# A change to a kernel

A Trainium2 kernel in Tile for eight cores. Each change is traced through the code before it is run; then its result is given, and at the end why.

## The kernel

This version passes the check below.

~~~python
import math
import numpy as np
import concourse.bass as bass
import concourse.tile as tile
from concourse import mybir
from concourse.libnrt import (
    PhysicalAddress,
    get_dma_mask_from_physical,
    logical_to_physical_core_id,
)
_N_CORES = 8
BF = mybir.dt.bfloat16
F32 = mybir.dt.float32
ACT = mybir.ActivationFunctionType
ALU = mybir.AluOpType
EPS = 1e-5
G = 32
def input_shard_spec():
    w = ("core_a", "core_b", "hbm")
    spec = {"L0_attn_x": (w, None, None)}
    for k in ("w1", "w2"):
        spec["L0_ffn_%s_w" % k] = (w, None)
        spec["L0_ffn_%s_s" % k] = (w,)
    for k in ("h1", "h2"):
        spec["L0_ffn_%s_w" % k] = (("core_a", "core_b"), "hbm")
        spec["L0_ffn_%s_s" % k] = (("core_a", "core_b"),)
    return spec
def _buckets():
    n = -(np.arange(G)[None, :] - np.arange(G)[:, None])
    ret = (n < 0) * 16
    a = np.abs(n)
    large = 8 + (a >= 12) * 1 + (a >= 16) * 1 + (a >= 23) * 1
    return ret + np.where(a < 8, a, large)
def _consts():
    import ml_dtypes
    eye = np.eye(128)
    cen = np.eye(128) - 1.0 / 128
    b = _buckets()
    R = np.zeros((128, 8, 32))
    L = np.zeros((128, 8, 32))
    for m in range(8):
        for jj in range(4):
            j = 4 * m + jj
            for i in range(32):
                R[jj * 32 + b[i, j], m, i] = 1
            L[jj * 32 : (jj + 1) * 32, m, j] = 1
    return np.concatenate(
        [eye, cen, R.reshape(128, 256), L.reshape(128, 256)], axis=1
    ).astype(ml_dtypes.bfloat16)
K1, C1 = 0.703952253, 2.38924456
MAGIC = 0x5F1FFFF9
def kernel(tc: tile.TileContext, ins: dict, outs: list) -> None:
    nc = tc.nc
    P = 128
    out = outs[0]
    cst = nc.inline_tensor(_consts(), name="cst")
    V, S, T, GP = nc.vector, nc.scalar, nc.tensor, nc.gpsimd
    from contextlib import ExitStack
    with ExitStack() as es:
        cp = es.enter_context(tc.tile_pool(name="const", bufs=1))
        wk = es.enter_context(tc.tile_pool(name="work", bufs=2))
        ps = es.enter_context(tc.psum_pool(name="ps", bufs=4))
        pl = es.enter_context(tc.psum_pool(name="pl", bufs=2))
        def bank(dt=F32, name="b"):
            return ps.tile([P, 512 if dt == F32 else 1024], dt, name=name, tag="m")
        x = cp.tile([P, 2, 2, P], BF, name="x")
        xsrc = ins["L0_attn_x"][:, :, :].rearrange("c (p t) d -> c p t d", t=2)
        rows = cp.tile([16, P], BF, name="rows")
        rows2 = cp.tile([5, P], BF, name="rows2")
        cs = cp.tile([P, 768], BF, name="cs")
        eye, cen = cs[:, 0:128], cs[:, 128:256]
        wqk = cp.tile([P, P], BF, name="wqk")
        wh = cp.tile([P, 512], BF, name="wh")
        bh = cp.tile([1, 512], BF, name="bh")
        wo = cp.tile([P, 2, P], BF, name="wo")
        w12 = cp.tile([P, P], BF, name="w12")
        h12 = cp.tile([P, 2, 256], BF, name="h12")
        s12 = cp.tile([P, 3], BF, name="s12")
        w3 = cp.tile([P, 512], BF, name="w3")
        def vec(name):
            a = ins[name]
            return a[:, :] if len(a.shape) == 2 else a[:].rearrange("(k d) -> k d", d=P)
        LNG, LNB, BQK, GA, BE = 0, 1, 2, 3, 7
        BO, S3, EMB = 0, 1, 2
        nc.sync.dma_start(out=x[:, 0], in_=xsrc[0])
        nc.scalar.dma_start(out=rows[LNG : LNG + 1, :], in_=vec("L0_attn_ln_g"))
        nc.sync.dma_start(out=rows[LNB : LNB + 1, :], in_=vec("L0_attn_ln_b"))
        nc.scalar.dma_start(out=cs[:], in_=cst[:, :])
        nc.sync.dma_start(out=x[:, 1], in_=xsrc[1])
        nc.sync.dma_start(out=wqk[:], in_=ins["L0_attn_W_qk"][:, :])
        nc.sync.dma_start(out=wh[:], in_=ins["L0_attn_W_h"][:, :])
        for q, k in ((0, "w1"), (1, "w2")):
            nc.sync.dma_start(out=w12[64 * q : 64 * q + 64, :], in_=ins["L0_ffn_%s_w" % k][:, :])
        for q, k in ((0, "h1"), (1, "h2")):
            nc.sync.dma_start(out=h12[:, q, :], in_=ins["L0_ffn_%s_w" % k][:, :])
        nc.sync.dma_start(out=wo[:], in_=ins["L0_attn_W_out"][:, :].rearrange("(k p) d -> p k d", p=P))
        nc.sync.dma_start(out=w3[:], in_=ins["L0_ffn_w3_w"][:, :])
        GP.dma_start(out=rows[BQK : BQK + 1, :], in_=vec("L0_attn_b_qk"))
        GP.dma_start(out=rows[GA : GA + 4, :], in_=vec("L0_attn_os_gamma"))
        GP.dma_start(out=rows[BE : BE + 4, :], in_=vec("L0_attn_os_beta"))
        nc.scalar.dma_start(out=bh[:], in_=ins["L0_attn_b_h"][:].rearrange("(o d) -> o d", o=1))
        for dst, k in ((s12[0:64, 0:1], "w1"), (s12[64:128, 0:1], "w2"), (s12[:, 1:2], "h1"), (s12[:, 2:3], "h2")):
            (GP if k[0] == "h" else nc.scalar).dma_start(
                out=dst, in_=ins["L0_ffn_%s_s" % k][:].rearrange("(d o) -> d o", o=1)
            )
        GP.dma_start(out=rows2[BO : BO + 1, :], in_=vec("L0_attn_b_out"))
        GP.dma_start(out=rows2[S3 : S3 + 1, :], in_=vec("L0_ffn_w3_s"))
        emb = ins["L0_attn_rel_emb"][:, :].rearrange("b o -> o b")
        for q in range(4):
            nc.sync.dma_start(out=rows2[EMB : EMB + 1, 32 * q : 32 * q + 32], in_=emb)
        ones = cp.tile([1, 256], BF, name="ones")
        V.memset(ones[:], 1.0)
        biasT = cp.tile([P, P], BF, name="biasT")
        V.memset(biasT[:], -1e30)
        warm = cp.tile([1, 1], BF, name="warm")
        S.activation(warm[:], ones[:, 0:1], ACT.Silu)
        def rsqrt(v, tag):
            shp = list(v.shape)
            y0 = wk.tile(shp, F32, name="y0" + tag)
            t = wk.tile(shp, F32, name="t" + tag)
            w = wk.tile(shp, F32, name="w" + tag)
            r = wk.tile(shp, F32, name="r" + tag)
            V.tensor_scalar(
                y0[:].bitcast(mybir.dt.int32), v[:].bitcast(mybir.dt.int32), -0.5, float(MAGIC), ALU.mult, ALU.add
            )
            V.tensor_tensor(t[:], v[:], y0[:], ALU.mult)
            V.tensor_tensor(t[:], t[:], y0[:], ALU.mult)
            V.scalar_tensor_tensor(w[:], t[:], -C1, y0[:], ALU.add, ALU.mult)
            V.tensor_tensor(t[:], v[:], w[:], ALU.mult)
            V.scalar_tensor_tensor(t[:], t[:], 0.5 * K1 ** 3, w[:], ALU.mult, ALU.mult)
            V.scalar_tensor_tensor(r[:], t[:], -1.5 * K1, w[:], ALU.add, ALU.mult)
            return r
        st_ = {}
        def ln0(c):
            d = st_[c] = {}
            xt = x[:, c]
            st = wk.tile([P, 2, 6], F32, name="st")
            mv = wk.tile([P, 2, 2], F32, name="mv")
            for t in range(2):
                V.bn_stats(st[:, t, :], xt[:, t, :])
                V.bn_aggr(mv[:, t, :], st[:, t, :])
            va = wk.tile([P, 4], F32, name="va")
            V.tensor_scalar(va[:, 2:4], mv[:, :, 1], 1.0 + EPS, EPS * EPS, ALU.mult, ALU.add)
            V.tensor_scalar(va[:, 0:2], mv[:, :, 1], EPS, None, ALU.add)
            rr = rsqrt(va, "0")
            n = wk.tile([P, 2, P], BF, name="n")
            xp = wk.tile([P, 2, P], BF, name="xp")
            np_ = bank(BF, "np_")[:, 0:256].rearrange("p (t q) -> p t q", t=2)
            for t in range(2):
                V.tensor_scalar(
                    n[:, t, :], xt[:, t, :], mv[:, t, 0:1], rr[:, 2 + t : 3 + t], ALU.subtract, ALU.mult
                )
                T.transpose(np_[:, t, :], n[:, t, :], eye)
            for t in range(2):
                GP.tensor_scalar(
                    xp[:, t, :], xt[:, t, :], mv[:, t, 0:1], rr[:, t : t + 1], ALU.subtract, ALU.mult
                )
            d.update(mv=mv, xp=xp, np_=np_)
        def nt(c):
            d = st_[c]
            nT = wk.tile([P, 256], BF, name="nT")
            V.tensor_scalar(
                nT[:].rearrange("p (q t) -> p t q", t=2), d["np_"], cols[:, LNG : LNG + 1], cols[:, LNB : LNB + 1],
                ALU.mult, ALU.add,
            )
            d["nT"] = nT
        def proj(c):
            d = st_[c]
            nT = d["nT"]
            qp = bank(F32, "qp")[:, 0:256]
            T.matmul(qp, lhsT=wqk[:], rhs=nT[:], start=True, stop=True)
            qk = wk.tile([P, 256], BF, name="qk")
            S.activation(qk[:], qp, ACT.Silu, bias=cols[:, BQK : BQK + 1])
            vp = bank(F32, "vp")[:].rearrange("p (t e) -> p t e", t=2)
            for t in range(2):
                T.matmul(vp[:, t, :], lhsT=ones[:, :128], rhs=bh[:, 0:256], start=True, stop=False)
                T.matmul(vp[:, t, :], lhsT=nT[:, 128 * t : 128 * t + 128], rhs=wh[:, 0:256], start=False, stop=True)
            v = wk.tile([P, 2, 256], BF, name="v")
            S.activation(v[:], vp, ACT.Silu)
            gp = bank(F32, "gp")[:].rearrange("p (t e) -> p t e", t=2)
            for e in range(2):
                es_ = slice(256 + 128 * e, 384 + 128 * e)
                T.matmul(gp[:, e, :], lhsT=bh[:, es_], rhs=ones[:], start=True, stop=False)
                T.matmul(gp[:, e, :], lhsT=wh[:, es_], rhs=nT[:], start=False, stop=True)
            gate = wk.tile([P, 2, 256], BF, name="gate")
            S.activation(gate[:], gp, ACT.Silu)
            hd = wk.tile([P, 4, 256], BF, name="hd")
            for h in (3, 1, 2, 0):
                V.tensor_scalar(
                    hd[:, h, :], qk[:], hc[:, 0, h : h + 1], hc[:, 1, h : h + 1], ALU.mult, ALU.add
                )
            d.update(v=v, gate=gate, hd=hd)
        def scores(c):
            d = st_[c]
            hd = d["hd"]
            lp = bank(F32, "lp")[:].rearrange("p (t e) -> p t e", t=2)
            for t in range(2):
                T.matmul(lp[:, t, :], lhsT=hd[:, 3, 128 * t : 128 * t + 128], rhs=hd[:, 1, :], start=True, stop=True)
            sl = wk.tile([P, 2, 256], BF, name="sl")
            S.activation(sl[:], lp, ACT.Copy)
            sp = bank(F32, "sp")[:, 0:256].rearrange("p (t e) -> p t e", t=2)
            for t in range(2):
                ts_ = slice(128 * t, 128 * t + 128)
                T.matmul(sp[:, t, :], lhsT=eye, rhs=biasT[:], start=True, stop=False)
                T.matmul(sp[:, t, :], lhsT=hd[:, 2, ts_], rhs=hd[:, 0, ts_], start=False, stop=True)
            rl = wk.tile([P, 2, P], BF, name="rl")
            S.activation(rl[:], sp, ACT.Relu)
            at_ = wk.tile([P, 2, P], BF, name="at_")
            V.tensor_tensor(at_[:], rl[:], rl[:], ALU.mult)
            d.update(sl=sl, at=at_)
        def attn(c):
            d = st_[c]
            v, sl, at_ = d["v"], d["sl"], d["at"]
            op = bank(F32, "op")[:].rearrange("p (t e) -> p t e", t=2)
            for e in range(2):
                es_ = slice(128 * e, 128 * e + 128)
                for t in range(2):
                    T.matmul(op[:, e, :], lhsT=v[:, t, es_], rhs=sl[:, t, :], start=(t == 0), stop=False)
                for t in range(2):
                    ts_ = slice(128 * t, 128 * t + 128)
                    T.matmul(op[:, e, ts_], lhsT=v[:, t, es_], rhs=at_[:, t, :], start=False, stop=(t == 1))
            gT = wk.tile([P, 2, 256], BF, name="gT")
            V.tensor_tensor(gT[:], op, d["gate"][:], ALU.mult)
            yp = bank(F32, "yp")[:, 0:256]
            T.matmul(yp, lhsT=eye, rhs=d["xp"][:].rearrange("p t d -> p (t d)"), start=True, stop=False)
            T.matmul(yp, lhsT=ones[:, :128], rhs=bor[:].rearrange("p t d -> p (t d)"), start=False, stop=False)
            yp = yp.rearrange("p (t d) -> p t d", t=2)
            gv = gT[:].rearrange("p e (q t) -> p e t q", t=2)
            for t in range(2):
                for e in range(2):
                    T.matmul(
                        yp[:, t, :], lhsT=gv[:, e, t, :], rhs=woc[:, e, :], start=False, stop=(t == 1 and e == 1)
                    )
            d["yp"] = yp
        RS = 1.0 / math.sqrt(P)
        def rms(src, tag, bias=None):
            sq = wk.tile([P, 2, P], BF, name="sq" + tag)
            ss = wk.tile([P, 2], F32, name="ss" + tag)
            for t in range(2):
                kw = {"bias": bias[:, t : t + 1]} if bias is not None else {}
                S.activation(sq[:, t, :], src[:, t, :], ACT.Square, scale=RS, accum_out=ss[:, t : t + 1], **kw)
            vv = wk.tile([P, 2], F32, name="vv" + tag)
            V.tensor_scalar(vv[:], ss[:], EPS, None, ALU.add)
            return rsqrt(vv, tag)
        def mid(c):
            d = st_[c]
            yp, mv = d["yp"], d["mv"]
            nm = wk.tile([P, 2], F32, name="nm")
            V.tensor_scalar(nm[:], mv[:, :, 0], -RS, None, ALU.mult)
            r1 = rms(yp, "1")
            x1 = wk.tile([P, 2, P], F32, name="x1")
            for t in range(2):
                V.scalar_tensor_tensor(x1[:, t, :], yp[:, t, :], r1[:, t : t + 1], x[:, c, t, :], ALU.mult, ALU.add)
            r2 = rms(x1, "2", nm)
            z = wk.tile([P, 2, P], BF, name="z")
            zp = bank(BF, "zp")[:, 0:256]
            for t in range(2):
                V.tensor_scalar(
                    z[:, t, :], x1[:, t, :], mv[:, t, 0:1], r2[:, t : t + 1], ALU.subtract, ALU.mult
                )
                T.transpose(zp[:, 128 * t : 128 * t + 128], z[:, t, :], eye)
            zT = wk.tile([P, 256], BF, name="zT")
            V.tensor_copy(zT[:], zp)
            d.update(x1=x1, zT=zT)
        def wglu(q, k):
            return evw[:].rearrange("p r (o h) -> p h (r o)", h=2)[:, q, 128 * k : 128 * k + 128]
        def whid(li, i, k):
            return evh[li][:, 2 * k + i // 2, 128 * (i % 2) : 128 * (i % 2) + 128]
        def glu(c):
            d = st_[c]
            zT = d["zT"]
            sa = wk.tile([P, 4, 256], BF, name="sa")
            u0 = wk.tile([P, 4, 256], BF, name="u0")
            ap_ = pl.tile([P, 4, 256], F32, name="ap_", tag="l")
            bp_ = pl.tile([P, 4, 256], F32, name="bp_", tag="l")
            for k2 in range(0, 4, 2):
                for k in (k2, k2 + 1):
                    T.matmul(ap_[:, k, :], lhsT=wglu(0, k), rhs=zT[:], start=True, stop=True)
                for k in (k2, k2 + 1):
                    T.matmul(bp_[:, k, :], lhsT=wglu(1, k), rhs=zT[:], start=True, stop=True)
            for k in range(0, 4, 2):
                S.activation(sa[:, k : k + 2, :], ap_[:, k : k + 2, :], ACT.Silu)
                V.tensor_tensor(u0[:, k : k + 2, :], bp_[:, k : k + 2, :], sa[:, k : k + 2, :], ALU.mult)
            d["u"] = u0
        def hid(c, li):
            d = st_[c]
            prev = d["u"]
            hp = pl.tile([P, 4, 256], F32, name="hp", tag="l")
            u = wk.tile([P, 4, 256], BF, name="u%d" % (li + 1))
            for k2 in range(0, 4, 2):
                for k in (k2, k2 + 1):
                    for i in range(4):
                        T.matmul(
                            hp[:, k, :], lhsT=whid(li, i, k), rhs=prev[:, i, :],
                            start=(i == 0), stop=(i == 3),
                        )
                S.activation(u[:, k2 : k2 + 2, :], hp[:, k2 : k2 + 2, :], ACT.Gelu)
            d["u"] = u
        def last(c):
            d = st_[c]
            prev = d["u"]
            fp = bank(F32, "fp")[:, 0:256].rearrange("p (t d) -> p t d", t=2)
            for t in range(2):
                for i in range(4):
                    T.matmul(
                        fp[:, t, :], lhsT=prev[:, i, 128 * t : 128 * t + 128], rhs=w3T[:, i, :],
                        start=(i == 0), stop=(i == 3),
                    )
            r3 = rms(fp, "3")
            ob = cp.tile([P, 2, P], BF, name="ob%d" % c)
            for t in range(2):
                V.scalar_tensor_tensor(
                    ob[:, t, :], fp[:, t, :], r3[:, t : t + 1], d["x1"][:, t, :], ALU.mult, ALU.add
                )
            d["ob"] = ob
        ln0(0)
        rp = bank(BF, "rp")[:, 0:16]
        T.transpose(rp[:, :11], rows[:11, :], cs[:11, :11])
        cols = cp.tile([P, 16], F32, name="cols")
        V.tensor_copy(cols[:, :11], rp[:, :11])
        hc = cp.tile([P, 2, 4], F32, name="hc")
        for w, base in ((0, GA), (1, BE)):
            V.tensor_scalar(hc[:, w, 0:1], cols[:, base : base + 1], 1.0 / G, None, ALU.mult)
            V.tensor_scalar(hc[:, w, 1:2], cols[:, base + 1 : base + 2], 1.0 / 256, None, ALU.mult)
            V.tensor_copy(hc[:, w, 2:4], cols[:, base + 2 : base + 4])
        nt(0)
        proj(0)
        ln0(1)
        rp2 = bank(BF, "rp2")[:, 0:16]
        T.transpose(rp2[:, :3], rows2[:3, :], cs[:3, :3])
        cols2 = cp.tile([P, 4], F32, name="cols2")
        V.tensor_copy(cols2[:, :3], rp2[:, :3])
        re = cp.tile([P, 8, 32], BF, name="re")
        V.tensor_scalar(
            re[:], cs[:, 256:512].rearrange("p (m i) -> p m i", m=8), cols2[:, EMB : EMB + 1], None, ALU.mult
        )
        bp = bank(F32, "bp")[:, 0:32]
        for m in range(8):
            T.matmul(
                bp[:32, :], lhsT=cs[:, 512 + 32 * m : 544 + 32 * m], rhs=re[:, m, :], start=(m == 0), stop=(m == 7)
            )
        for q in range(4):
            V.tensor_scalar(
                biasT[32 * q : 32 * q + 32, 32 * q : 32 * q + 32], bp[:32, :], math.sqrt(128.0), None, ALU.mult
            )
        sf = cp.tile([P, 3], F32, name="sf")
        V.tensor_copy(sf[:], s12[:])
        w12s = cp.tile([P, P], BF, name="w12s")
        V.tensor_scalar(w12s[:], w12[:], sf[:, 0:1], None, ALU.mult)
        h12s = cp.tile([P, 2, 256], BF, name="h12s")
        for q in range(2):
            V.tensor_scalar(h12s[:, q, :], h12[:, q, :], sf[:, 1 + q : 2 + q], None, ALU.mult)
        wt = bank(BF, "wt")[:, 0:640]
        T.transpose(wt[:, 0:128], w12s[:], eye)
        for i in range(4):
            T.transpose(wt[:, 128 + 128 * i : 256 + 128 * i], h12s[:, i // 2, 128 * (i % 2) : 128 * (i % 2) + 128], eye)
        mine = cp.tile([P, 640], BF, name="mine")
        V.tensor_copy(
            mine[:, 0:128].rearrange("p (o h) -> p h o", h=2), wt[:, 0:128].rearrange("p (h o) -> p h o", h=2)
        )
        V.tensor_copy(mine[:, 128:640], wt[:, 128:640])
        evw = cp.tile([P, 8, 128], BF, name="evw")
        evh = [cp.tile([P, 8, 256], BF, name="evh%d" % i) for i in range(2)]
        evs = (evw, evh[0], evh[1])
        with tc.collective(replica_groups=[list(range(8))], shared_outs=[e[:] for e in evs], sems=3) as cc:
            cuts = ((0, 128), (128, 384), (384, 640))
            incs = []
            for i, (a, b) in enumerate(cuts):
                incs.append(
                    cc.remote_dma_broadcast_einops(
                        evs[i][:], mine[:, a:b], remote_sem=cc.sems[i], repeat="R p f -> S p R f"
                    )
                )
            for i in range(3):
                cc.wait_inc(cc.sems[i], incs[i], acquire=[evs[i][:]])
        scores(0)
        nt(1)
        proj(1)
        wos = cp.tile([P, 2], F32, name="wos")
        V.tensor_reduce(wos[:], wo[:], mybir.AxisListType.X, ALU.add)
        V.tensor_scalar(wos[:], wos[:], 1.0 / P, None, ALU.mult)
        woc = cp.tile([P, 2, P], BF, name="woc")
        for k in range(2):
            V.tensor_scalar(woc[:, k, :], wo[:, k, :], wos[:, k : k + 1], None, ALU.subtract)
        bob = cp.tile([P, 1], BF, name="bob")
        V.tensor_copy(bob[:], cols2[:, BO : BO + 1])
        bop = bank(F32, "bop")[:, 0:128]
        T.matmul(bop[:1, :], lhsT=bob[:], rhs=cen, start=True, stop=True)
        bor = cp.tile([1, 2, P], BF, name="bor")
        for k in range(2):
            V.tensor_copy(bor[:, k, :], bop[:1, :])
        c3 = cp.tile([P, P], BF, name="c3")
        w3T = cp.tile([P, 4, P], BF, name="w3T")
        def w3prep():
            V.tensor_scalar(c3[:], cen, cols2[:, S3 : S3 + 1], None, ALU.mult)
            wp = bank(F32, "wp")[:].rearrange("p (k o) -> p k o", k=4)
            for k in range(4):
                T.matmul(wp[:, k, :], lhsT=w3[:, 128 * k : 128 * k + 128], rhs=c3[:], start=True, stop=True)
            S.activation(w3T[:], wp, ACT.Copy)
        attn(0)
        mid(0)
        scores(1)
        glu(0)
        attn(1)
        w3prep()
        mid(1)
        glu(1)
        hid(0, 0)
        hid(1, 0)
        hid(0, 1)
        hid(1, 1)
        last(0)
        last(1)
        obs = [st_[0]["ob"], st_[1]["ob"]]
        land = cp.tile([P, 2, 8, 256], BF, name="land")
        orow = out[:, :, :].rearrange("(r c) (p t) d -> c p r (t d)", c=2, t=2)
        with tc.collective(
            replica_groups=[list(range(8))], shared_outs=[land[:]], sems=2
        ) as cc:
            for arm in tc.SwitchCoreId([mybir.EngineType.Pool, mybir.EngineType.SP], n=256):
                rank = arm.logical % 8
                node = arm.node_id_4
                root = logical_to_physical_core_id(arm.logical - rank, node, trn_type="TRN2")
                me = arm.pa.phys
                if rank == 0:
                    cc.wait_entry_barrier(synchronizes=[land[:]])
                    for c in range(2):
                        nc.sync.dma_start(
                            out=orow[c][:, 0], in_=obs[c][:].rearrange("p t d -> p (t d)")
                        )
                        inc = 0
                        for r in range(1, 8):
                            ph = logical_to_physical_core_id(arm.logical + r, node, trn_type="TRN2")
                            inc += bin(get_dma_mask_from_physical(ph, root)).count("1")
                        cc.wait_inc(cc.sems[c], inc, acquire=[land[:, c]])
                        nc.sync.dma_start(out=orow[c][:, 1:8], in_=land[:, c, 1:8, :])
                else:
                    pa = PhysicalAddress.from_phys(root, node_id=node)
                    for c in range(2):
                        cc.remote_dma(
                            land[:, c, rank, :],
                            obs[c][:].rearrange("p t d -> p (t d)"),
                            remote_sem=cc.sems[c],
                            pid=pa.pnc,
                            routing_id=pa.rid,
                            dma_engine_mask=get_dma_mask_from_physical(me, root),
                        )
~~~

## The check

Each version is built for the chip and then run in the instruction-level simulator with its race detector on. The run must end, and the outputs must be finite and agree with the reference within bounds. A version can fail by a data race, a semaphore race, a deadlock, NaN or inf, wrong values, a read of memory that it has not written, or a refusal by the build. The simulator fills memory that was never written with NaN and refuses most reads of bytes that still belong to an earlier tile. Tile gives a tile its slot at its first write; tiles of one tag take their slots in the order in which the code first writes them, while other ready work may be reordered; a deadlock over slots is found when the kernel is built.

## Change 1, to the kernel above

~~~diff
--- before.py
+++ after.py
@@ -59,8 +59,7 @@
     with ExitStack() as es:
         cp = es.enter_context(tc.tile_pool(name="const", bufs=1))
         wk = es.enter_context(tc.tile_pool(name="work", bufs=2))
-        ps = es.enter_context(tc.psum_pool(name="ps", bufs=4))
-        pl = es.enter_context(tc.psum_pool(name="pl", bufs=2))
+        ps = es.enter_context(tc.psum_pool(name="ps", bufs=8))
         def bank(dt=F32, name="b"):
             return ps.tile([P, 512 if dt == F32 else 1024], dt, name=name, tag="m")
         x = cp.tile([P, 2, 2, P], BF, name="x")
@@ -71,7 +70,15 @@
         eye, cen = cs[:, 0:128], cs[:, 128:256]
         wqk = cp.tile([P, P], BF, name="wqk")
         wh = cp.tile([P, 512], BF, name="wh")
-        bh = cp.tile([1, 512], BF, name="bh")
+        bh = cp.tile([P, 512], BF, name="bh")
+        ones = cp.tile([P, 256], BF, name="ones")
+        V.memset(ones[:], 0.0)
+        V.memset(ones[0:1, :], 1.0)
+        V.memset(bh[:], 0.0)
+        biasT = cp.tile([P, P], BF, name="biasT")
+        V.memset(biasT[:], -1e30)
+        warm = cp.tile([1, 1], BF, name="warm")
+        S.activation(warm[:], ones[0:1, 0:1], ACT.Silu)
         wo = cp.tile([P, 2, P], BF, name="wo")
         w12 = cp.tile([P, P], BF, name="w12")
         h12 = cp.tile([P, 2, 256], BF, name="h12")
@@ -82,53 +89,41 @@
             return a[:, :] if len(a.shape) == 2 else a[:].rearrange("(k d) -> k d", d=P)
         LNG, LNB, BQK, GA, BE = 0, 1, 2, 3, 7
         BO, S3, EMB = 0, 1, 2
-        nc.sync.dma_start(out=x[:, 0], in_=xsrc[0])
-        nc.scalar.dma_start(out=rows[LNG : LNG + 1, :], in_=vec("L0_attn_ln_g"))
-        nc.sync.dma_start(out=rows[LNB : LNB + 1, :], in_=vec("L0_attn_ln_b"))
-        nc.scalar.dma_start(out=cs[:], in_=cst[:, :])
-        nc.sync.dma_start(out=x[:, 1], in_=xsrc[1])
-        nc.sync.dma_start(out=wqk[:], in_=ins["L0_attn_W_qk"][:, :])
-        nc.sync.dma_start(out=wh[:], in_=ins["L0_attn_W_h"][:, :])
+        def ld(dst, src):
+            nc.sync.dma_start(out=dst, in_=src)
+        ld(x[:, 0], xsrc[0])
+        ld(cs[:, 0:256], cst[:, 0:256])
+        ld(rows[LNG : LNG + 1, :], vec("L0_attn_ln_g"))
+        ld(rows[LNB : LNB + 1, :], vec("L0_attn_ln_b"))
+        ld(rows[BQK : BQK + 1, :], vec("L0_attn_b_qk"))
+        ld(wqk[:], ins["L0_attn_W_qk"][:, :])
+        ld(x[:, 1], xsrc[1])
+        ld(wh[:], ins["L0_attn_W_h"][:, :])
+        ld(bh[0:1, :], ins["L0_attn_b_h"][:].rearrange("(o d) -> o d", o=1))
         for q, k in ((0, "w1"), (1, "w2")):
-            nc.sync.dma_start(out=w12[64 * q : 64 * q + 64, :], in_=ins["L0_ffn_%s_w" % k][:, :])
+            ld(w12[64 * q : 64 * q + 64, :], ins["L0_ffn_%s_w" % k][:, :])
+        ld(cs[:, 256:768], cst[:, 256:768])
         for q, k in ((0, "h1"), (1, "h2")):
-            nc.sync.dma_start(out=h12[:, q, :], in_=ins["L0_ffn_%s_w" % k][:, :])
-        nc.sync.dma_start(out=wo[:], in_=ins["L0_attn_W_out"][:, :].rearrange("(k p) d -> p k d", p=P))
-        nc.sync.dma_start(out=w3[:], in_=ins["L0_ffn_w3_w"][:, :])
-        GP.dma_start(out=rows[BQK : BQK + 1, :], in_=vec("L0_attn_b_qk"))
+            ld(h12[:, q, :], ins["L0_ffn_%s_w" % k][:, :])
+        ld(wo[:], ins["L0_attn_W_out"][:, :].rearrange("(k p) d -> p k d", p=P))
+        ld(w3[:], ins["L0_ffn_w3_w"][:, :])
         GP.dma_start(out=rows[GA : GA + 4, :], in_=vec("L0_attn_os_gamma"))
         GP.dma_start(out=rows[BE : BE + 4, :], in_=vec("L0_attn_os_beta"))
-        nc.scalar.dma_start(out=bh[:], in_=ins["L0_attn_b_h"][:].rearrange("(o d) -> o d", o=1))
+        GP.dma_start(
+            out=rows2[EMB : EMB + 1, :].rearrange("o (q b) -> o q b", q=4),
+            in_=ins["L0_attn_rel_emb"][:, :].rearrange("b o -> o b").unsqueeze(1).broadcast_to([1, 4, 32]),
+        )
         for dst, k in ((s12[0:64, 0:1], "w1"), (s12[64:128, 0:1], "w2"), (s12[:, 1:2], "h1"), (s12[:, 2:3], "h2")):
-            (GP if k[0] == "h" else nc.scalar).dma_start(
-                out=dst, in_=ins["L0_ffn_%s_s" % k][:].rearrange("(d o) -> d o", o=1)
-            )
+            GP.dma_start(out=dst, in_=ins["L0_ffn_%s_s" % k][:].rearrange("(d o) -> d o", o=1))
         GP.dma_start(out=rows2[BO : BO + 1, :], in_=vec("L0_attn_b_out"))
         GP.dma_start(out=rows2[S3 : S3 + 1, :], in_=vec("L0_ffn_w3_s"))
-        emb = ins["L0_attn_rel_emb"][:, :].rearrange("b o -> o b")
-        for q in range(4):
-            nc.sync.dma_start(out=rows2[EMB : EMB + 1, 32 * q : 32 * q + 32], in_=emb)
-        ones = cp.tile([1, 256], BF, name="ones")
-        V.memset(ones[:], 1.0)
-        biasT = cp.tile([P, P], BF, name="biasT")
-        V.memset(biasT[:], -1e30)
-        warm = cp.tile([1, 1], BF, name="warm")
-        S.activation(warm[:], ones[:, 0:1], ACT.Silu)
-        def rsqrt(v, tag):
-            shp = list(v.shape)
-            y0 = wk.tile(shp, F32, name="y0" + tag)
-            t = wk.tile(shp, F32, name="t" + tag)
-            w = wk.tile(shp, F32, name="w" + tag)
-            r = wk.tile(shp, F32, name="r" + tag)
-            V.tensor_scalar(
-                y0[:].bitcast(mybir.dt.int32), v[:].bitcast(mybir.dt.int32), -0.5, float(MAGIC), ALU.mult, ALU.add
-            )
-            V.tensor_tensor(t[:], v[:], y0[:], ALU.mult)
-            V.tensor_tensor(t[:], t[:], y0[:], ALU.mult)
-            V.scalar_tensor_tensor(w[:], t[:], -C1, y0[:], ALU.add, ALU.mult)
-            V.tensor_tensor(t[:], v[:], w[:], ALU.mult)
-            V.scalar_tensor_tensor(t[:], t[:], 0.5 * K1 ** 3, w[:], ALU.mult, ALU.mult)
-            V.scalar_tensor_tensor(r[:], t[:], -1.5 * K1, w[:], ALU.add, ALU.mult)
+        pk = {}
+        for p in (-0.5, 0.5):
+            pk[p] = cp.tile([P, 2], F32, name="pk%d" % (p > 0))
+            V.memset(pk[p][:], p)
+        def power(src, p, tag):
+            r = wk.tile(list(src.shape), F32, name="pw" + tag)
+            GP.tensor_tensor(r[:], src, pk[p][:], ALU.pow)
             return r
         st_ = {}
         def ln0(c):
@@ -139,23 +134,28 @@
             for t in range(2):
                 V.bn_stats(st[:, t, :], xt[:, t, :])
                 V.bn_aggr(mv[:, t, :], st[:, t, :])
-            va = wk.tile([P, 4], F32, name="va")
-            V.tensor_scalar(va[:, 2:4], mv[:, :, 1], 1.0 + EPS, EPS * EPS, ALU.mult, ALU.add)
-            V.tensor_scalar(va[:, 0:2], mv[:, :, 1], EPS, None, ALU.add)
-            rr = rsqrt(va, "0")
+            vb = wk.tile([P, 2], F32, name="vb")
+            V.tensor_scalar(vb[:], mv[:, :, 1], EPS * EPS / (1.0 + EPS), None, ALU.add)
+            r12 = power(vb[:], -0.5, "a")
+            ve = wk.tile([P, 2], F32, name="ve")
+            V.tensor_scalar(ve[:], mv[:, :, 1], EPS, None, ALU.add)
+            nm = wk.tile([P, 2], F32, name="nm")
+            V.tensor_scalar(nm[:], mv[:, :, 0], -1.0, None, ALU.mult)
+            xc = wk.tile([P, 2, P], F32, name="xc")
+            for t in range(2):
+                S.activation(xc[:, t, :], xt[:, t, :], ACT.Identity, bias=nm[:, t : t + 1])
             n = wk.tile([P, 2, P], BF, name="n")
             xp = wk.tile([P, 2, P], BF, name="xp")
             np_ = bank(BF, "np_")[:, 0:256].rearrange("p (t q) -> p t q", t=2)
             for t in range(2):
                 V.tensor_scalar(
-                    n[:, t, :], xt[:, t, :], mv[:, t, 0:1], rr[:, 2 + t : 3 + t], ALU.subtract, ALU.mult
+                    n[:, t, :], xt[:, t, :], mv[:, t, 0:1], r12[:, t : t + 1], ALU.subtract, ALU.mult
                 )
                 T.transpose(np_[:, t, :], n[:, t, :], eye)
-            for t in range(2):
-                GP.tensor_scalar(
-                    xp[:, t, :], xt[:, t, :], mv[:, t, 0:1], rr[:, t : t + 1], ALU.subtract, ALU.mult
-                )
-            d.update(mv=mv, xp=xp, np_=np_)
+            r11 = power(ve[:], -0.5, "b")
+            for t in range(2):
+                S.activation(xp[:, t, :], xc[:, t, :], ACT.Copy, scale=r11[:, t : t + 1])
+            d.update(xc=xc, ve=ve, mv=mv, xp=xp, np_=np_)
         def nt(c):
             d = st_[c]
             nT = wk.tile([P, 256], BF, name="nT")
@@ -173,7 +173,7 @@
             S.activation(qk[:], qp, ACT.Silu, bias=cols[:, BQK : BQK + 1])
             vp = bank(F32, "vp")[:].rearrange("p (t e) -> p t e", t=2)
             for t in range(2):
-                T.matmul(vp[:, t, :], lhsT=ones[:, :128], rhs=bh[:, 0:256], start=True, stop=False)
+                T.matmul(vp[:, t, :], lhsT=ones[:, 0:128], rhs=bh[:, 0:256], start=True, stop=False)
                 T.matmul(vp[:, t, :], lhsT=nT[:, 128 * t : 128 * t + 128], rhs=wh[:, 0:256], start=False, stop=True)
             v = wk.tile([P, 2, 256], BF, name="v")
             S.activation(v[:], vp, ACT.Silu)
@@ -187,7 +187,7 @@
             hd = wk.tile([P, 4, 256], BF, name="hd")
             for h in (3, 1, 2, 0):
                 V.tensor_scalar(
-                    hd[:, h, :], qk[:], hc[:, 0, h : h + 1], hc[:, 1, h : h + 1], ALU.mult, ALU.add
+                    hd[:, h, :], qk[:], cols[:, GA + h : GA + h + 1], cols[:, BE + h : BE + h + 1], ALU.mult, ALU.add
                 )
             d.update(v=v, gate=gate, hd=hd)
         def scores(c):
@@ -197,14 +197,14 @@
             for t in range(2):
                 T.matmul(lp[:, t, :], lhsT=hd[:, 3, 128 * t : 128 * t + 128], rhs=hd[:, 1, :], start=True, stop=True)
             sl = wk.tile([P, 2, 256], BF, name="sl")
-            S.activation(sl[:], lp, ACT.Copy)
+            S.activation(sl[:], lp, ACT.Copy, scale=1.0 / 256)
             sp = bank(F32, "sp")[:, 0:256].rearrange("p (t e) -> p t e", t=2)
             for t in range(2):
                 ts_ = slice(128 * t, 128 * t + 128)
                 T.matmul(sp[:, t, :], lhsT=eye, rhs=biasT[:], start=True, stop=False)
                 T.matmul(sp[:, t, :], lhsT=hd[:, 2, ts_], rhs=hd[:, 0, ts_], start=False, stop=True)
             rl = wk.tile([P, 2, P], BF, name="rl")
-            S.activation(rl[:], sp, ACT.Relu)
+            S.activation(rl[:], sp, ACT.Relu, scale=1.0 / G)
             at_ = wk.tile([P, 2, P], BF, name="at_")
             V.tensor_tensor(at_[:], rl[:], rl[:], ALU.mult)
             d.update(sl=sl, at=at_)
@@ -223,8 +223,9 @@
             V.tensor_tensor(gT[:], op, d["gate"][:], ALU.mult)
             yp = bank(F32, "yp")[:, 0:256]
             T.matmul(yp, lhsT=eye, rhs=d["xp"][:].rearrange("p t d -> p (t d)"), start=True, stop=False)
-            T.matmul(yp, lhsT=ones[:, :128], rhs=bor[:].rearrange("p t d -> p (t d)"), start=False, stop=False)
             yp = yp.rearrange("p (t d) -> p t d", t=2)
+            for t in range(2):
+                T.matmul(yp[:, t, :], lhsT=bob[:], rhs=cen, start=False, stop=False)
             gv = gT[:].rearrange("p e (q t) -> p e t q", t=2)
             for t in range(2):
                 for e in range(2):
@@ -233,34 +234,50 @@
                     )
             d["yp"] = yp
         RS = 1.0 / math.sqrt(P)
-        def rms(src, tag, bias=None):
+        def sumsq(src, tag):
             sq = wk.tile([P, 2, P], BF, name="sq" + tag)
             ss = wk.tile([P, 2], F32, name="ss" + tag)
             for t in range(2):
-                kw = {"bias": bias[:, t : t + 1]} if bias is not None else {}
-                S.activation(sq[:, t, :], src[:, t, :], ACT.Square, scale=RS, accum_out=ss[:, t : t + 1], **kw)
-            vv = wk.tile([P, 2], F32, name="vv" + tag)
-            V.tensor_scalar(vv[:], ss[:], EPS, None, ALU.add)
-            return rsqrt(vv, tag)
+                S.activation(sq[:, t, :], src[:, t, :], ACT.Square, scale=RS, accum_out=ss[:, t : t + 1])
+            return ss
         def mid(c):
             d = st_[c]
-            yp, mv = d["yp"], d["mv"]
-            nm = wk.tile([P, 2], F32, name="nm")
-            V.tensor_scalar(nm[:], mv[:, :, 0], -RS, None, ALU.mult)
-            r1 = rms(yp, "1")
-            x1 = wk.tile([P, 2, P], F32, name="x1")
-            for t in range(2):
-                V.scalar_tensor_tensor(x1[:, t, :], yp[:, t, :], r1[:, t : t + 1], x[:, c, t, :], ALU.mult, ALU.add)
-            r2 = rms(x1, "2", nm)
+            yp, mv, xc = d["yp"], d["mv"], d["xc"]
+            ss = sumsq(yp, "1")
+            sx = wk.tile([P, 2], F32, name="sx")
+            pr = wk.tile([P, 2, P], BF, name="pr")
+            for t in range(2):
+                V.scalar_tensor_tensor(
+                    pr[:, t, :], yp[:, t, :], 2.0 / P, xc[:, t, :], ALU.mult, ALU.mult, accum_out=sx[:, t : t + 1]
+                )
+            va = wk.tile([P, 2], F32, name="va")
+            V.tensor_scalar(va[:], ss[:], EPS, None, ALU.add)
+            s1 = power(va[:], 0.5, "c")
+            da = wk.tile([P, 2], F32, name="da")
+            V.tensor_tensor(da[:], va[:], d["ve"][:], ALU.mult)
+            V.tensor_tensor(da[:], da[:], ss[:], ALU.add)
+            db = wk.tile([P, 2], F32, name="db")
+            for t in range(2):
+                V.scalar_tensor_tensor(
+                    db[:, t : t + 1], s1[:, t : t + 1], sx[:, t : t + 1], da[:, t : t + 1], ALU.mult, ALU.add
+                )
+            r2 = power(db[:], -0.5, "d")
+            w = wk.tile([P, 2, P], F32, name="w")
+            for t in range(2):
+                V.scalar_tensor_tensor(w[:, t, :], xc[:, t, :], s1[:, t : t + 1], yp[:, t, :], ALU.mult, ALU.add)
             z = wk.tile([P, 2, P], BF, name="z")
             zp = bank(BF, "zp")[:, 0:256]
             for t in range(2):
-                V.tensor_scalar(
-                    z[:, t, :], x1[:, t, :], mv[:, t, 0:1], r2[:, t : t + 1], ALU.subtract, ALU.mult
-                )
+                V.tensor_scalar(z[:, t, :], w[:, t, :], r2[:, t : t + 1], None, ALU.mult)
                 T.transpose(zp[:, 128 * t : 128 * t + 128], z[:, t, :], eye)
             zT = wk.tile([P, 256], BF, name="zT")
             V.tensor_copy(zT[:], zp)
+            r1 = power(va[:], -0.5, "e")
+            x1 = wk.tile([P, 2, P], F32, name="x1")
+            for t in range(2):
+                GP.tensor_scalar(
+                    x1[:, t, :], w[:, t, :], r1[:, t : t + 1], mv[:, t, 0:1], ALU.mult, ALU.add
+                )
             d.update(x1=x1, zT=zT)
         def wglu(q, k):
             return evw[:].rearrange("p r (o h) -> p h (r o)", h=2)[:, q, 128 * k : 128 * k + 128]
@@ -271,30 +288,29 @@
             zT = d["zT"]
             sa = wk.tile([P, 4, 256], BF, name="sa")
             u0 = wk.tile([P, 4, 256], BF, name="u0")
-            ap_ = pl.tile([P, 4, 256], F32, name="ap_", tag="l")
-            bp_ = pl.tile([P, 4, 256], F32, name="bp_", tag="l")
             for k2 in range(0, 4, 2):
-                for k in (k2, k2 + 1):
-                    T.matmul(ap_[:, k, :], lhsT=wglu(0, k), rhs=zT[:], start=True, stop=True)
-                for k in (k2, k2 + 1):
-                    T.matmul(bp_[:, k, :], lhsT=wglu(1, k), rhs=zT[:], start=True, stop=True)
-            for k in range(0, 4, 2):
-                S.activation(sa[:, k : k + 2, :], ap_[:, k : k + 2, :], ACT.Silu)
-                V.tensor_tensor(u0[:, k : k + 2, :], bp_[:, k : k + 2, :], sa[:, k : k + 2, :], ALU.mult)
+                ap_ = bank(F32, "ap_")[:].rearrange("p (k n) -> p k n", k=2)
+                bp_ = bank(F32, "bp_")[:].rearrange("p (k n) -> p k n", k=2)
+                for k in range(2):
+                    T.matmul(ap_[:, k, :], lhsT=wglu(0, k2 + k), rhs=zT[:], start=True, stop=True)
+                for k in range(2):
+                    T.matmul(bp_[:, k, :], lhsT=wglu(1, k2 + k), rhs=zT[:], start=True, stop=True)
+                S.activation(sa[:, k2 : k2 + 2, :], ap_, ACT.Silu)
+                V.tensor_tensor(u0[:, k2 : k2 + 2, :], bp_, sa[:, k2 : k2 + 2, :], ALU.mult)
             d["u"] = u0
         def hid(c, li):
             d = st_[c]
             prev = d["u"]
-            hp = pl.tile([P, 4, 256], F32, name="hp", tag="l")
             u = wk.tile([P, 4, 256], BF, name="u%d" % (li + 1))
             for k2 in range(0, 4, 2):
-                for k in (k2, k2 + 1):
+                hp = bank(F32, "hp")[:].rearrange("p (k n) -> p k n", k=2)
+                for k in range(2):
                     for i in range(4):
                         T.matmul(
-                            hp[:, k, :], lhsT=whid(li, i, k), rhs=prev[:, i, :],
+                            hp[:, k, :], lhsT=whid(li, i, k2 + k), rhs=prev[:, i, :],
                             start=(i == 0), stop=(i == 3),
                         )
-                S.activation(u[:, k2 : k2 + 2, :], hp[:, k2 : k2 + 2, :], ACT.Gelu)
+                S.activation(u[:, k2 : k2 + 2, :], hp, ACT.Gelu)
             d["u"] = u
         def last(c):
             d = st_[c]
@@ -306,7 +322,9 @@
                         fp[:, t, :], lhsT=prev[:, i, 128 * t : 128 * t + 128], rhs=w3T[:, i, :],
                         start=(i == 0), stop=(i == 3),
                     )
-            r3 = rms(fp, "3")
+            vf = wk.tile([P, 2], F32, name="vf")
+            V.tensor_scalar(vf[:], sumsq(fp, "3")[:], EPS, None, ALU.add)
+            r3 = power(vf[:], -0.5, "f")
             ob = cp.tile([P, 2, P], BF, name="ob%d" % c)
             for t in range(2):
                 V.scalar_tensor_tensor(
@@ -318,11 +336,7 @@
         T.transpose(rp[:, :11], rows[:11, :], cs[:11, :11])
         cols = cp.tile([P, 16], F32, name="cols")
         V.tensor_copy(cols[:, :11], rp[:, :11])
-        hc = cp.tile([P, 2, 4], F32, name="hc")
-        for w, base in ((0, GA), (1, BE)):
-            V.tensor_scalar(hc[:, w, 0:1], cols[:, base : base + 1], 1.0 / G, None, ALU.mult)
-            V.tensor_scalar(hc[:, w, 1:2], cols[:, base + 1 : base + 2], 1.0 / 256, None, ALU.mult)
-            V.tensor_copy(hc[:, w, 2:4], cols[:, base + 2 : base + 4])
+        V.tensor_scalar(cols[:, LNG : LNG + 1], cols[:, LNG : LNG + 1], (1.0 + EPS) ** -0.5, None, ALU.mult)
         nt(0)
         proj(0)
         ln0(1)
@@ -341,7 +355,7 @@
             )
         for q in range(4):
             V.tensor_scalar(
-                biasT[32 * q : 32 * q + 32, 32 * q : 32 * q + 32], bp[:32, :], math.sqrt(128.0), None, ALU.mult
+                biasT[32 * q : 32 * q + 32, 32 * q : 32 * q + 32], bp[:32, :], math.sqrt(128.0) * G, None, ALU.mult
             )
         sf = cp.tile([P, 3], F32, name="sf")
         V.tensor_copy(sf[:], s12[:])
@@ -382,13 +396,8 @@
         woc = cp.tile([P, 2, P], BF, name="woc")
         for k in range(2):
             V.tensor_scalar(woc[:, k, :], wo[:, k, :], wos[:, k : k + 1], None, ALU.subtract)
-        bob = cp.tile([P, 1], BF, name="bob")
-        V.tensor_copy(bob[:], cols2[:, BO : BO + 1])
-        bop = bank(F32, "bop")[:, 0:128]
-        T.matmul(bop[:1, :], lhsT=bob[:], rhs=cen, start=True, stop=True)
-        bor = cp.tile([1, 2, P], BF, name="bor")
-        for k in range(2):
-            V.tensor_copy(bor[:, k, :], bop[:1, :])
+        bob = cp.tile([P, P], BF, name="bob")
+        V.tensor_copy(bob[:], cols2[:, BO : BO + 1].to_broadcast([P, P]))
         c3 = cp.tile([P, P], BF, name="c3")
         w3T = cp.tile([P, 4, P], BF, name="w3T")
         def w3prep():
~~~

### Trace

1. Hunks in order.
   - Pool `pl` goes and `ps` becomes 8 slots of tag "m".
   - `bh` and `ones` become 128 partitions, zeroed, with row 0 holding data. `biasT` and `warm` move up.
   - Loads are reordered. `cs` loads in two parts, `rows2[EMB]` in one broadcast DMA, and the `s12` pieces go on the Pool queue.
   - `rsqrt` becomes `power` on Pool, with tiles `pk0` and `pk1`.
   - `ln0` gains `vb`, `ve`, `nm` and `xc`; `xp` moves to ScalarE.
   - The `hc` scaling moves into `sl`, `rl` and `biasT`. `cols[:, LNG]` is rescaled.
   - `bor` and `bop` give way to a [P, P] `bob`.
   - `mid` is rewritten around `w`, `sx` and `da`/`db`.
   - `glu` and `hid` use one-bank tiles. `last` uses `power`.

2. PSUM space. Before: 4 one-bank slots plus 2 slots of 4·256·4 = 4096 bytes, so 4 + 4 = 8 banks. Now: 8 slots of 2 KiB, exactly 8 banks. `wt` takes 640 of 1024 bf16 elements, so it stays in one bank. It fits, with nothing spare.

3. Can slots of tag "m" deadlock? First writes run: np_0, rp, qp0, vp0, gp0, np_1, rp2, bp (eight), then wt, lp0, sp0, qp1, vp1, gp1, op0, yp0, zp0, lp1, sp1, then ap/bp twice, op1, yp1, wp, zp1, four tiles for glu(1), hp eight times, fp0, fp1.
   - The ninth tile, wt, needs one free slot. np_0 is read by `nt(0)`, which is traced earlier and needs only `cols`; `cols` needs rp, which is already allocated.
   - The longest holder early on is np_1. `nt(1)` reads it before qp1 is first written, and `nt` takes no PSUM.
   - In the middle, yp0 is last read by the `w` instructions of `mid(0)`. These depend on `power`, `xc` and `ss`, none of which needs a later bank; zp0 comes after `w`.
   - ap_ and bp_ are read within the same k2 trip.
   - At the end, fp0 is held while fp1 is written: two tiles.
   
   No release waits on a tile eight places later, so the order always has a free slot ahead of it.

4. Do accumulation bits clash in the shared banks? The Trainium skill's PSUM page says a first matmul clears the bits of its whole bank for the quadrants written. In `hid`, k = 0 runs i = 0..3 to its end before k = 1 starts, so the cleared bits belong to a finished group. In `glu` each matmul is its own group. In `attn`, the `eye`/`xp` matmul starts over all 256 columns of yp, then `bob`/`cen` and `woc` add with `start=False` onto set bits.

5. Bias by K = 128. Who writes rows 1..127 of `bh` and `ones`? `V.memset(ones[:], 0.0)`, then `V.memset(ones[0:1, :], 1.0)`, then `V.memset(bh[:], 0.0)`; later `ld(bh[0:1, :], ...)` overlaps the memset, and Tile orders the two writes. The product is 1·bh[0] plus 127 zero terms, in both vp and gp. All bytes are written before they are read.

6. Loads. `rows` rows 0..10: LNG 0, LNB 1, BQK 2, GA 3..6, BE 7..10, all loaded; the transpose reads `rows[:11]`. `rows2` rows 0..2: BO, S3, EMB. The EMB source goes [32,1] → [1,32] → [1,1,32] → [1,4,32] with a zero step on the source, and the destination is [1,4,32] over 128 contiguous columns. The DMA page allows a repeated source. `cs` columns 0:256 and 256:768 cover all 768. No dtype changes arise on the SP queue that the earlier SP loads did not have.

7. Is the Pool `pow` legal? `GP.tensor_tensor(r[:], src, pk[p][:], ALU.pow)`: src is `vb`, `ve`, `va`, `db` or `vf`, all [P,2] float32 in SBUF, as are `pk` and `r`. No operand lies in PSUM. `pk[-0.5]` and `pk[0.5]` are memset first. The Trainium skill does not say whether Pool has pow, so this remains open, with no printed line against it.

8. Layer norm algebra. Old: (var·(1+EPS)+EPS²)^-½ = (1+EPS)^-½·(var+EPS²/(1+EPS))^-½. New: `vb` holds the second bracket, and `cols[:, LNG]` takes the factor (1+EPS)^-½ before `nt(0)`. LNB is untouched. `xc = x - mean` through Identity with bias `nm = -mean`; `xp = xc·r11` equals the former xp. The per-partition scale on ACT.Copy is an ordinary scale operand in SBUF.

9. Scores. Old hd0 carried 1/G, hd1 carried 1/256. lp is linear in hd1, so `scale=1.0 / 256` at `sl` restores it. sp old = q·k/G + bias; new = q·k + G·bias, with Relu of 1/G times that. The `biasT` blocks take `math.sqrt(128.0) * G`, and the -1e30 fill stays hugely negative, giving 0 after Relu. Equal.

10. Bias of the output projection. Out[p,d] = Σk bob[k,p]·cen[k,d], and `bob[k,p] = cols2[k, BO]` for every p. That is the centred bias in each row, for t = 0 and t = 1. `bob` is written before `attn(0)`.

11. `mid` algebra. With s1 = va^½, w = xc·s1 + yp = s1·(x1 − mean). mean(w²) = va·var + s1·mean(2·xc·yp) + ss. `sx` sums 2/P·yp·xc; `da = va·ve + ss`, ve = var + EPS; `db = s1·sx + da`. Hence db = va·(mean((x1−mean)²) + EPS), and w·db^-½ is the former z. Can db go negative? It is a square mean plus EPS·va, summed in float32; cancellation would need yp almost equal to −s1·xc in every column, which random data does not give. x1 = w·r1 + mean returns yp·r1 + x. All Pool operands there (`w`, `r1`, `mv`) are in SBUF.

12. Operands of `scalar_tensor_tensor` with `accum_out`: yp is the one PSUM input, xc is in SBUF, `pr` is bf16, `sx` is float32. The PSUM page's limit of one PSUM tensor input for a VectorE instruction holds. If the accumulator adds, step 11 stands; the Trainium skill says only that there is an accumulator output, so this is the second open point.

13. Work tags at 2 buffers: `xc`, `ve`, `mv`, `nm`, `xp` are each allocated once per c, so c = 0 and c = 1 take separate slots. The `power` tags a to f are each used once per c. `va` now exists only in `mid`, `w` likewise. No third allocation occurs.

14. Collectives are unchanged: `mine`, `evs`, `land`, `obs` keep their shapes, and `wglu(0, k2 + k)` and `whid(li, i, k2 + k)` visit k = 0..3. `sa` and `u0` are filled in halves 0:2 and 2:4.

15. Weighing. No fault was followed to a failure. The riskiest new accesses are the Pool pow and the accumulating product; their operands are legal by memory and dtype. The riskiest shared resource, the eight slots, closes with `nt(1)` and the `w` lines preceding the reuse. The forecast is a pass, with a build refusal as the chief alternative.

Verdict before the run: it passes the check (chance of passing: 77 in 100).

### Result

The version passed the check.

## Why change 1 passed

A near version was refused by the build:

~~~text
ValueError: I-159: Engine Pool is invalid for TensorScalarPtr instruction. Must be DVE. A scalar_tensor_tensor runs only on the Vector engine (DVE), and the compiler refuses the program. Use nc.vector.scalar_tensor_tensor
~~~

From that version to this one (the hunks that bear on the fault; 4 others are left out):

~~~diff
--- before.py
+++ after.py
@@ -122,7 +122,7 @@
             pk[p] = cp.tile([P, 2], F32, name="pk%d" % (p > 0))
             V.memset(pk[p][:], p)
-        def power(src, add, p, tag):
+        def power(src, p, tag):
             r = wk.tile(list(src.shape), F32, name="pw" + tag)
-            GP.scalar_tensor_tensor(r[:], src, add, pk[p][:], ALU.add, ALU.pow)
+            GP.tensor_tensor(r[:], src, pk[p][:], ALU.pow)
             return r
         st_ = {}
@@ -135,5 +135,7 @@
                 V.bn_stats(st[:, t, :], xt[:, t, :])
                 V.bn_aggr(mv[:, t, :], st[:, t, :])
-            r12 = power(mv[:, :, 1], EPS * EPS / (1.0 + EPS), -0.5, "a")
+            vb = wk.tile([P, 2], F32, name="vb")
+            V.tensor_scalar(vb[:], mv[:, :, 1], EPS * EPS / (1.0 + EPS), None, ALU.add)
+            r12 = power(vb[:], -0.5, "a")
             ve = wk.tile([P, 2], F32, name="ve")
             V.tensor_scalar(ve[:], mv[:, :, 1], EPS, None, ALU.add)
@@ -249,7 +251,9 @@
                     pr[:, t, :], yp[:, t, :], 2.0 / P, xc[:, t, :], ALU.mult, ALU.mult, accum_out=sx[:, t : t + 1]
                 )
-            s1 = power(ss[:], EPS, 0.5, "c")
+            va = wk.tile([P, 2], F32, name="va")
+            V.tensor_scalar(va[:], ss[:], EPS, None, ALU.add)
+            s1 = power(va[:], 0.5, "c")
             da = wk.tile([P, 2], F32, name="da")
-            V.scalar_tensor_tensor(da[:], ss[:], EPS, d["ve"][:], ALU.add, ALU.mult)
+            V.tensor_tensor(da[:], va[:], d["ve"][:], ALU.mult)
             V.tensor_tensor(da[:], da[:], ss[:], ALU.add)
             db = wk.tile([P, 2], F32, name="db")
~~~

The easiest place to break was the new power on Pool. The code takes an inverse root in `GP.tensor_tensor(r[:], src, pk[p][:], ALU.pow)`: two SBUF tensors, no scalar between them, and `pk[p]` filled by `V.memset(pk[p][:], p)`. Pool has no PSUM access by the skill pages; `src` is always a float32 work tile in SBUF, so that rule is met too.

The near version wrote `GP.scalar_tensor_tensor(r[:], src, add, pk[p][:], ALU.add, ALU.pow)`. Its message states the deciding rule: a scalar_tensor_tensor, built as TensorScalarPtr, runs only on the Vector engine, so the build refuses Pool. This version keeps the power on Pool and moves the addition out of it: `vb` is made by `V.tensor_scalar(vb[:], mv[:, :, 1], EPS * EPS / (1.0 + EPS), None, ALU.add)`, and `va` likewise before `s1 = power(va[:], 0.5, "c")`. The remaining `scalar_tensor_tensor` calls are all on `V`. No run here shows the chip.

The other risk was PSUM. Eight one-bank slots fill it exactly, and every holder is read out before its slot comes round: `np_` of the second half by `nt(1)`, `yp` by the `w` instructions. The algebra holds as well: `db` equals `va` times the sum of EPS and the former mean square of `x1` less the mean, so `z` is unchanged apart from rounding.

The trace in hindsight. The forecast was right. Steps 2 and 3 recount: eight banks, and eight first writes from `np_` to `bp` before `wt`. Steps 8 to 11 decided the values, and their identities recount.

Step 7 met the real risk but did not close it: it checked memory and shape, then left pow on Pool open. The result settles that the build and simulator accept `tensor_tensor` with pow there. Step 12's open point, that `accum_out` adds, is settled by the agreeing values.

Step 6 on dtypes rested on input types that are not printed, and step 11's "random data does not give" on input values that are not printed.

To carry over. When arithmetic moves to Pool, check each instruction form as well as its operands' memory: by the build message a `scalar_tensor_tensor` is refused there, while this version's `tensor_tensor` with pow is accepted.
